# A change to a kernel

A Trainium2 kernel in raw Bass. Each change is traced through the code before it is run; then its result is given, and at the end why.

## The inputs

From the reference program:

~~~python
kernel_name = 'mk_gnn_resnorm_d2_gnn_r8_f751b6'
~~~

The reference program's inputs, by name, type and shape:

~~~text
x: float32 [6250, 128]
src: int32 [200000]
dst: int32 [200000]
edge_attr_128: float32 [200000, 128]
L0_gnn_Wq: float32 [8, 128, 16]
L0_gnn_Wk: float32 [8, 128, 16]
L0_gnn_Wv: float32 [8, 128, 16]
L0_gnn_Wke: float32 [8, 128, 16]
L0_gnn_Wve: float32 [8, 128, 16]
L0_gnn_gq: float32 [8, 16]
L0_gnn_bq: float32 [8, 16]
L0_gnn_gk: float32 [8, 16]
L0_gnn_bk: float32 [8, 16]
L0_gnn_gv: float32 [8, 16]
L0_gnn_bv: float32 [8, 16]
L0_gnn_gke: float32 [8, 16]
L0_gnn_bke: float32 [8, 16]
L0_gnn_gve: float32 [8, 16]
L0_gnn_bve: float32 [8, 16]
L0_gnn_relk_W: float32 [32, 16]
L0_gnn_relk_b: float32 [16]
L0_gnn_relk_g: float32 [16]
L0_gnn_relk_beta: float32 [16]
L0_gnn_relv_W: float32 [32, 16]
L0_gnn_relv_b: float32 [16]
L0_gnn_relv_g: float32 [16]
L0_gnn_relv_beta: float32 [16]
L0_gnn_z_W: float32 [16, 16]
L0_gnn_z_b: float32 [16]
L0_gnn_z_g: float32 [16]
L0_gnn_z_beta: float32 [16]
L1_gnn_W1: float32 [128, 128]
L1_gnn_b1: float32 [128]
L1_gnn_W2: float32 [128, 128]
L1_gnn_b2: float32 [128]
L1_gnn_W3: float32 [128, 128]
L1_gnn_b3: float32 [128]
~~~

## The kernel

This version passes the check below. Parts that the changes do not touch are left out, as marked.

~~~python
import concourse.bass as bass
import numpy as np
from concourse import mybir
F32 = mybir.dt.float32
I32 = mybir.dt.int32
F16 = mybir.dt.float16
BF16 = mybir.dt.bfloat16
ALU = mybir.AluOpType
ACT = mybir.ActivationFunctionType
AX = mybir.AxisListType.X
P = 128
WN = 64
ST = 8
SE = P * ST
NEG = -1.0e30
WD = 48
TN = 8
class Track:
    def __init__(self, sem, lag=None):
        self.sem, self.n, self.ops, self.seen, self.lag = sem, 0, [], {}, lag
    def wait(self, *tokens):
        for sem, val in tokens:
            if self.seen.get(sem.name, 0) < val:
                self.seen[sem.name] = val
                self.ops.append(lambda e, s=sem, v=val: e.wait_ge(s, v))
    def __call__(self, fn, *tokens):
        self.wait(*tokens)
        if self.lag is not None and self.n > self.lag:
            self.wait((self.sem, self.n - self.lag))
        self.n += 1
        self.ops.append(lambda e, s=self.sem: fn(e).then_inc(s, 1))
        return (self.sem, self.n)
    def raw(self, fn, *tokens):
        self.wait(*tokens)
        self.ops.append(fn)
    def now(self):
        return (self.sem, self.n)
class Slot:
    def __init__(self, sem):
        self.sem, self.n = sem, 0
    def dma(self, track, fn, *tokens):
        track.wait(*tokens)
        self.n += 16
        track.ops.append(lambda e: fn(e).then_inc(self.sem, 16))
        return (self.sem, self.n)
    def now(self):
        return (self.sem, self.n)
def gnn(nc, a, out, NW, NS, N):
    from contextlib import ExitStack
    NP = NW * P
    EP = NS * SE
    NC = NP + WN
    NB = EP // 64
    HD = 16
    with ExitStack() as ctx:
        arena = ctx.enter_context(nc.sbuf_tensor("arena", [P, 53100], F32))
        psum = ctx.enter_context(nc.psum_tensor("ps", [P, 8, 512], F32))
        kvp = nc.dram_tensor("kvp", [NP, 256], F32).ap()
        qtab = nc.dram_tensor("qtab", [NP, 136], F32).ap()
        qkd = nc.dram_tensor("qkd", [NB, 512], F32).ap()
        adj = nc.dram_tensor("adj", [P, (NP + P) * NW], BF16).ap()
        htab = [nc.dram_tensor(f"htab{i}", [NP, P], F32).ap() for i in range(3)]
        sem = lambda n: ctx.enter_context(nc.semaphore(n))
# ... lines 64 to 66 left out
        def slot(name):
            name = f"{name}_{phase[0]}"
            if name not in slots:
                slots[name] = Slot(sem("d_" + name))
            return slots[name]
# ... lines 72 to 74 left out
        q.V, q.A = Track(sem("s_dve"), 1), Track(sem("s_act"), 1)
        q.E, q.G, q.S = [Track(sem(f"s_{n}")) for n in ("pe", "pool", "sp")]
        allq = [q.V, q.A, q.E, q.G, q.S]
        kept = {}
        def join(new=""):
            q.V(lambda e: e.memset(mark[0:1, 8:9], 0.0), q.V.now())
            here = f"_{phase[0]}"
            ends = [t.now() for t in allq if t.n] + [s.now() for n, s in slots.items() if s.n and n.endswith(here)]
            for t in allq:
                t.wait(*ends)
            if new is not None:
                kept[phase[0]] = [(t.sem, t.n) for t in allq]
                phase[0] = new or len(kept)
                if phase[0] not in kept:
                    kept[phase[0]] = [(sem(f"s_{n}{phase[0]}"), 0) for n in ("dve", "act", "pe", "pool", "sp")]
                for t, (t.sem, t.n) in zip(allq, kept[phase[0]]):
                    pass
        def branch(i):
            held = []
            def enter(e):
                n = e.value_load(flags[0:1, i:i + 1], min_val=0, max_val=1)
                held.append(e.If(n > 0))
                held[-1].__enter__()
            for t in allq:
                t.ops.append(enter)
            def close():
                for t in allq:
                    t.ops.append(lambda e: held.pop().__exit__(None, None, None))
            return close
        top = [0]
        def mem(*shape, dt=F32, rows=P):
            n = int(np.prod(shape))
            o = top[0]
            top[0] += n
            assert top[0] <= 53100, top[0]
            ap = arena[0:rows, o:o + n]
            if dt is not F32:
                ap = ap.bitcast(dt)
            if len(shape) == 2:
                ap = ap.rearrange("p (a b) -> p a b", b=shape[1])
            if len(shape) == 3:
                ap = ap.rearrange("p (a b c) -> p a b c", b=shape[1], c=shape[2])
            return ap
        def bc(ap, n):
            return ap.unsqueeze(len(ap.shape)).to_broadcast(list(ap.shape) + [n])
        def mid(ap, n):
            return ap.unsqueeze(1).to_broadcast([ap.shape[0], n] + list(ap.shape[1:]))
        def heads(ap):
            return ap.rearrange("p (h d) -> p h d", d=HD)
        def TT(t, o, x, y, op, *w):
            return t(lambda e: e.tensor_tensor(o, x, y, op), *w)
        def TS(t, o, x, s1, s2, op0, op1, *w):
            if s2 is None:
                return t(lambda e: e.tensor_scalar(o, x, s1, None, op0), *w)
            return t(lambda e: e.tensor_scalar(o, x, s1, s2, op0, op1), *w)
        def RED(o, x, op, *w):
            return q.V(lambda e: e.tensor_reduce(o, x, AX, op), *w)
        def RCP(o, x, *w):
            return q.V(lambda e: e.reciprocal(o, x), *w)
        def AC(o, x, f, *w, bias=None, scale=1.0):
            if bias is None:
                return q.A(lambda e: e.activation(o, x, f, scale=scale), *w)
            return q.A(lambda e: e.activation(o, x, f, bias=bias, scale=scale), *w)
        def MM(o, l, r, *w, start=True, stop=True):
            return q.E(lambda e: e.matmul(o, l, r, start=start, stop=stop), *w)
        def TR(o, x, ident, *w):
            return q.E(lambda e: e.transpose(o, x, ident), *w)
        ident = mem(P)
        iota = mem(WN)
        ones = mem(P)
# ... lines 145 to 149 left out
        binfo = mem(NS, 2, dt=I32, rows=1)
# ... lines 151 to 171 left out
        v1 = q.V(lambda e: e.tensor_copy(binfo[:, :, 0], bl[:, 0, :]), d_in)
        v2 = TT(q.V, blf[:, 1, :], blf[:, 1, :], blf[:, 0, :], ALU.subtract, v)
        v2 = q.V(lambda e: e.tensor_copy(nx, blf[:, 1, :]), v2)
# ... lines 175 to 186 left out
        TK = mem(256)
        BK = mem(256)
# ... lines 189 to 207 left out
        def center(x, m, n, *w):
            v = RED(m, x, ALU.add, *w)
            v = TS(q.V, m, m, 1.0 / HD, None, ALU.mult, None, v)
            return TT(q.V, x, x, bc(m, HD), ALU.subtract, v)
# ... lines 212 to 215 left out
        BT = bdt.rearrange("p a d -> p (a d)")
        BB = bdb.rearrange("p a d -> p (a d)")
# ... lines 218 to 249 left out
        def nA(w):
            b = w % 2
            d = slot(f"xt{b}").dma(q.S, lambda e: e.dma_start(xt[:, b, :], a["xT"][:, w * P:(w + 1) * P]),
                                   *([hist["mm", w - 2]] if w > 1 else []))
            t = MM(psum[:, b, 0:384], xt[:, b, :], Wn, d, v_w5, *([hist["h", w - 2]] if w > 1 else []))
            hist["mm", w] = t
            s = AC(nsq[:, b, :], psum[:, b, 0:384], ACT.Square, t, *([hist["var", w - 2]] if w > 1 else []))
            r = RED(nva[:, b, :], heads(nsq[:, b, :]), ALU.add, s)
            hist["var", w] = r
            hist["sd", w] = AC(nsd[:, b, :], nva[:, b, :], ACT.Sqrt, r, m_eps, bias=epsL, scale=1.0 / HD)
# ... lines 260 to 277 left out
        def nC(w):
            b = w % 2
            for i in range(2):
                o = psum[:, 4 + b, i * P:(i + 1) * P]
                MM(o, nT[:, b, i * P:(i + 1) * P], BK[:, i * P:(i + 1) * P], hist["cT", w],
                   *([hist["kv", w - 2]] if w > 1 else []), stop=False)
                t = MM(o, ones[0:1, :], crow[:, i * P:(i + 1) * P], v_c, start=False)
            hist["mm2", w] = t
            c = AC(nkv[:, b, :], psum[:, 4 + b, 0:256], ACT.Copy, t,
                   *([slot(f"ko{b}").now()] if w > 1 else []))
            hist["kv", w] = c
            slot(f"ko{b}").dma(q.S, lambda e: e.dma_start(kvp[w * P:(w + 1) * P, :], nkv[:, b, :]), c)
# ... lines 290 to 299 left out
        top[0] = perm
        W = mem(512)
# ... lines 302 to 304 left out
        XB = 3
        xe = mem(XB, SE)
        GB = 3
# ... lines 308 to 322 left out
        oh = mem(2, ST, WN)
        dc = mem(ST)
        q.V.wait(v_w)
        V0 = q.V(lambda e: e.memset(acc, 0.0), v_w)
        V1 = q.V(lambda e: e.memset(accq, 0.0))
        V2 = q.V(lambda e: e.memset(vals, 1.0))
        xcnt = {}
        def val(b):
            return vals[:, b, :].rearrange("p (t f) -> p t f", f=265)
        regs = {}
        sx = {n: sem("x_" + n) for n in ("dve", "pe", "in", "act", "pt")}
        def init_regs(e, name):
            regs[name] = e.alloc_register("xc_" + name)
            e.reg_mov(regs[name], 0)
# ... lines 337 to 341 left out
        def pe_aggregate(s, parts, o_h, *w):
            b = s % 2
            for dst, lhs in parts[:-1]:
                for t in range(ST):
                    q.E.raw(lambda e, dst=dst, lhs=lhs, t=t: e.matmul(dst, lhs(t), o_h[:, t, :], start=t == 0, stop=t == ST - 1), *w)
            dst, lhs = parts[-1]
            for t in range(ST - 1):
                q.E.raw(lambda e, t=t: e.matmul(dst, lhs(t), o_h[:, t, :], start=t == 0, stop=False), *w)
            return q.E(lambda e: e.matmul(dst, lhs(ST - 1), o_h[:, ST - 1, :], start=False, stop=True))
        def pe_more(s, parts, o_h, sx):
            def f(e):
                n = e.value_load(binfo[0:1, s, 1:2], min_val=0, max_val=NP // WN)
                with e.If(n > 0), e.Fori(0, n) as i:
                    e.reg_add(regs["pe"], regs["pe"], 1)
                    e.wait_ge(sx["dve"], e.snap(regs["pe"], min_val=1, max_val=1 << 20))
                    last = None
                    for dst, lhs in parts:
                        for t in range(ST):
                            last = e.matmul(dst, lhs(t), o_h[:, t, :], start=t == 0, stop=t == ST - 1)
                    last.then_inc(sx["pe"], 1)
            q.E.raw(f)
        def dve_add(s, adds, o_h, dc, sx, *w):
            q.V.wait(*w)
            q.V.n += len(adds) + 2
            q_sem, done, na = q.V.sem, q.V.n - 1, len(adds)
            marks[0] = (marks[0] + 1) % 8
            m = marks[0]
            def f(e):
                n0 = e.value_load(binfo[0:1, s, 0:1], min_val=0, max_val=NP)
                for tgt, src in adds:
                    o = tgt(n0)
                    e.tensor_tensor(o, o, src, ALU.add).then_inc(q_sem, 1)
                e.tensor_copy(dc, dstrel[:, s, :]).then_inc(q_sem, 1)
                n = e.value_load(binfo[0:1, s, 1:2], min_val=0, max_val=NP // WN)
                e.reg_mov(regs["at"], n0)
                with e.If(n > 0), e.Fori(0, n) as i:
                    e.reg_add(regs["at"], regs["at"], WN)
                    at = e.snap(regs["at"], min_val=0, max_val=NP)
                    k = e.snap(regs["dve"], min_val=0, max_val=1 << 20)
                    ki = e.snap(regs["in"], min_val=0, max_val=1 << 20)
                    e.wait_ge(q_sem, done)
                    e.tensor_scalar(dc, dc, float(-WN), None, ALU.add).then_inc(sx["in"], 1)
                    e.wait_ge(sx["in"], ki + 1)
                    e.tensor_tensor(o_h, bc(dc, WN), mid(iota, ST), ALU.is_equal).then_inc(sx["dve"], 1)
                    e.wait_ge(sx["pe"], k + 1)
                    for tgt, src in adds:
                        o = tgt(at)
                        e.tensor_tensor(o, o, src, ALU.add).then_inc(sx["in"], 1)
                    e.wait_ge(sx["in"], ki + (1 + na))
                    e.reg_add(regs["dve"], regs["dve"], 1)
                    e.reg_add(regs["in"], regs["in"], 1 + na)
                e.memset(mark[0:1, m:m + 1], 0.0).then_inc(q_sem, 1)
            q.V.ops.append(f)
            return (q_sem, done + 1)
        H = {}
        def get(*k):
            return [H[k]] if k in H else []
        GR = ST // 2
        def load(s):
            b = s % XB
            d = slot(f"xe{b}").dma(q.S, lambda e: e.dma_start(xe[:, b, :], a["xe"][s]), *get("mm", s - XB, GR - 1))
            H["x", s] = d
        def gather(s):
            b = s % GB
            q.G.wait(*get("u", s - GB))
            for t in range(ST):
                ix = srci[:, s, t:t + 1]
                H["kg", s] = slot(f"kg{b}").dma(q.G, lambda e, t=t, ix=ix: e.indirect_dma_start(
                    kg[:, b, t, :], None, kvp, bass.IndirectOffsetOnAxis(ap=ix, axis=0)))
            q.G.wait(*get("qb", s - GB))
            for t in range(ST):
                ix = dsts[:, s, t:t + 1]
                H["qg", s] = slot(f"qg{b}").dma(q.G, lambda e, t=t, ix=ix: e.indirect_dma_start(
                    qg[:, b, t, :], None, qtab, bass.IndirectOffsetOnAxis(ap=ix, axis=0)))
        dsts = mem(NS, ST, dt=I32)
        d_ds = slot("dsts").dma(q.S, lambda e: e.dma_start(dsts, a["dst"].rearrange("p (s t) -> p s t", t=ST)))
        q.G.wait(d_ds)
        def grp(s, g):
            k = s * GR + g
            ps = psum[:, 2 * (k % 3):2 * (k % 3) + 2, :]
            for j in range(2):
                t = 2 * g + j
                H["mm", s, g] = MM(ps[:, j, :], xe[:, s % XB, t * P:(t + 1) * P], W, H["x", s], v_w,
                                   *get("tm", k - 3))
            b = k % 2
            H["sq", k] = AC(sq[:, b, :].rearrange("p (j f) -> p j f", j=2), ps[:, :, 0:256], ACT.Square, H["mm", s, g],
                            *get("va", k - 2))
        def grp1(k):
            H["va", k] = RED(va[:, k % 3, :], heads(sq[:, k % 2, :]), ALU.add, H["sq", k], *get("tm", k - 3))
        def grp2(k):
            b = k % 3
            H["sd", k] = AC(sd[:, b, :], va[:, b, :], ACT.Sqrt, H["va", k], *get("tm", k - 3), bias=epsL, scale=1.0 / HD)
        def grp3(k):
            s, g, b = k // GR, k % GR, k % 3
            ps = psum[:, 2 * (k % 3):2 * (k % 3) + 2, 256:512]
            r = RCP(va[:, b, :], sd[:, b, :], H["sd", k])
            o = tu[:, s % 2, 2 * g:2 * g + 2, :].rearrange("p j (h d) -> p j h d", d=HD)
            H["tm", k] = TT(q.V, o, ps.rearrange("p j (h d) -> p j h d", d=HD),
                            bc(va[:, b, :].rearrange("p (j h) -> p j h", j=2), HD), ALU.mult, r,
                            *get("sq2", s - 2))
        def sup1(s):
            b = s % 2
            u = tu[:, b, :, :]
            H["u", s] = TT(q.V, u, u, kg[:, s % GB, :, :], ALU.add, H["kg", s], H["tm", s * GR + GR - 1])
            H["sq2", s] = AC(sq2, u, ACT.Square, H["u", s], *get("va2", s - 1))
            H["pr", s] = TT(q.V, pr, u[:, :, 0:P], qg[:, s % GB, :, 0:P], ALU.mult, H["u", s], H["qg", s])
            H["qb", s] = q.V(lambda e: e.tensor_copy(c1, qg[:, s % GB, :, P:136]))
        def sup2(s):
            H["qr", s] = RED(qr, pr.rearrange("p t (h d) -> p t h d", d=HD), ALU.add, H["pr", s])
            H["va2", s] = RED(va2, sq2.rearrange("p t (h d) -> p t h d", d=HD), ALU.add, H["sq2", s], *get("sd2", s - 1))
            H["sd2", s] = AC(sd2, va2, ACT.Sqrt, H["va2", s], *get("r2", s - 1), bias=epsL, scale=1.0 / HD)
        def sup3(s):
            b = s % 2
            u = tu[:, b, :, :].rearrange("p t (h d) -> p t h d", d=HD)
            r = RCP(va2, sd2, H["sd2", s])
            H["r2", s] = r
            m = TT(q.V, qs[:, b, :, :], qr, va2[:, :, 0:8], ALU.mult, r, H["qr", s], *get("qo", s - 2), *get("q9", s - 2))
            m = TT(q.V, qs[:, b, :, :], qs[:, b, :, :], c1, ALU.add, m, H["qb", s])
            H["qo", s] = slot(f"qo{b}").dma(q.S, lambda e: e.dma_start(
                qkd[s * 16:(s + 1) * 16, :].rearrange("a (p f) -> (a p) f", f=64), qs[:, b, :, :]), m)
            H["q9", s] = AC(val(b)[:, :, 257:265], qs[:, b, :, :], ACT.Copy, m, V2, *get("add", s - 2))
            H["m2", s] = TT(q.V, c1, qs[:, b, :, :], va2[:, :, 8:16], ALU.mult, m)
        def sup4(s):
            b = s % 2
            u = tu[:, b, :, :].rearrange("p t (h d) -> p t h d", d=HD)
            BV = val(b)[:, :, P:256].rearrange("p t (h d) -> p t h d", d=HD)
            AV = val(b)[:, :, 0:P].rearrange("p t (h d) -> p t h d", d=HD)
            TT(q.V, BV, u[:, :, 8:16, :], bc(va2[:, :, 8:16], HD), ALU.mult, *get("ag", s - 2))
            TT(q.V, AV, u[:, :, 8:16, :], bc(c1, HD), ALU.mult, H["m2", s])
            H["oh", s] = TT(q.V, oh[:, b, :, :], bc(dstrel[:, s, :], WN), mid(iota, ST), ALU.is_equal)
        def agg_tile(e, s, t, o_h):
            return e.matmul(psum[0:WN, 6, 0:265], o_h[:, t, :], val(s % 2)[:, t, :], start=t == 0, stop=t == ST - 1)
        def turned(e, k):
            if k < 2:
                return e.transpose(psum[:, 7, k * WN:(k + 1) * WN], agS[:, k * P:(k + 1) * P], ident[0:WN, 0:WN])
            return e.transpose(psum[0:9, 7, 2 * WN:3 * WN], agS[:, 256:265], ident[0:WN, 0:WN])
        def agg(s, tiles):
            for t in tiles:
                H["ag", s] = q.E(lambda e, t=t: agg_tile(e, s, t, oh[:, s % 2, :, :]), H["oh", s], H["q9", s],
                                 *get("ev", s - 1))
        def evac(s):
            H["ev", s] = AC(agS, psum[0:WN, 6, 0:265], ACT.Copy, H["ag", s], *get("tr", s - 1))
        def tail(s):
# ... lines 485 to 499 left out
            def act_extra(e):
                n = e.value_load(binfo[0:1, s, 1:2], min_val=0, max_val=NP // WN)
                with e.If(n > 0), e.Fori(0, n) as i:
                    k = e.snap(regs["act"], min_val=0, max_val=1 << 20)
                    e.wait_ge(sx["pe"], k + 1)
                    e.activation(agS, psum[0:WN, 6, 0:265], ACT.Copy).then_inc(sx["act"], 1)
                    e.reg_add(regs["act"], regs["act"], 1)
            q.E.raw(pe_extra)
# ... lines 508 to 553 left out
        top[0] = perm
        W = mem(512)
# ... lines 556 to 562 left out
        top[0] = phase3
# ... lines 564 to 586 left out
        v1 = TS(q.V, b64, bf, 64.0, None, ALU.mult, None, v)
# ... lines 588 to 596 left out
        GW = 7
# ... lines 598 to 618 left out
        def masked(T, x, b0, b1, it, n, w0, gw, prev):
            m = mk[:, 0:gw, 0:n]
            m2 = mk2[:, 0:gw, 0:n]
            i_ = it.unsqueeze(1).to_broadcast([P, gw, n])
            v = T(lambda e: e.tensor_tensor(m, i_, bc(b0, n), ALU.is_ge), prev)
            v = T(lambda e: e.tensor_tensor(m2, i_, bc(b1, n), ALU.is_lt), v)
            v = T(lambda e: e.tensor_tensor(m, m, m2, ALU.mult), v)
            v = T(lambda e: e.tensor_scalar(m, m, -NEG, NEG, ALU.mult, ALU.add), v)
            x3 = x
            v = T(lambda e: e.tensor_tensor(x3, x3, bc(m, 8), ALU.add), v)
            return v
        rounds = {n: sem("l_" + n) for n in ("jo", "j2", "jo2")}
        def log_sum(w0):
# ... lines 632 to 643 left out
            X = ck[:, 0:gw, :].rearrange("p w (i h) -> p w i h", h=8)
            v = masked(q.V, X, b0, b1, iot2, 128, w0, gw, dk)
            XH = ck[:, 0:gw, :].rearrange("p w (i h) -> p w h i", h=8)
# ... lines 647 to 654 left out
            def pool_more(e, s_ld=s_ld, gw=gw):
                n = e.value_load(nbi[0:1, 0:1], min_val=0, max_val=NB)
                with e.If(n > 0), e.Fori(0, n) as j:
                    k = e.snap(regs["lg"], min_val=0, max_val=1 << 16)
                    e.wait_ge(s_lg, k + 1)
                    e.reg_add(regs["lg"], regs["lg"], 1)
                    for i in range(gw):
                        e.indirect_dma_start(ck[:, i, 0:512], None, qkd,
                                             bass.IndirectOffsetOnAxis(ap=bidx[:, i:i + 1], axis=0)).then_inc(s_ld, 16)
            def act_more(e, w0=w0, gw=gw):
                n = e.value_load(nbi[0:1, 0:1], min_val=0, max_val=NB)
                with e.If(n > 0), e.Fori(0, n) as j:
                    ki = e.snap(regs["la"], min_val=0, max_val=1 << 20)
                    e.wait_ge(s_lv, ki + (NSTEP - NTAIL))
                    e.reg_add(regs["la"], regs["la"], NSTEP)
                    e.activation(cr[:, 0:gw, :], cr[:, 0:gw, :], ACT.Exp).then_inc(s_la, 1)
                    e.activation(ck[:, 0:gw, 0:512], ck[:, 0:gw, 0:512], ACT.Exp).then_inc(s_la, 1)
            NSTEP, NTAIL = 17, 4
            def dve_more(e, s_ld=s_ld, sem_v=sem_v, done=done, w0=w0, gw=gw, b0=b0, b1=b1, bfw=bfw, m_=m_, s_=s_):
                n = e.value_load(nbi[0:1, 0:1], min_val=0, max_val=NB)
                X = ck[:, 0:gw, 0:512].rearrange("p w (i h) -> p w i h", h=8)
                XH = ck[:, 0:gw, 0:512].rearrange("p w (i h) -> p w h i", h=8)
# ... lines 677 to 681 left out
                with e.If(n > 0), e.Fori(0, n) as j:
                    k = e.snap(regs["lv"], min_val=0, max_val=1 << 16)
                    ki = e.snap(regs["li"], min_val=0, max_val=1 << 20)
                    def do(ins):
                        step[0] += 1
                        ins.then_inc(s_lv, 1)
                        e.wait_ge(s_lv, ki + step[0])
                    T = lambda fn, *w: do(fn(e))
# ... lines 690 to 710 left out
                    e.reg_add(regs["li"], regs["li"], NSTEP)
                e.tensor_scalar(iot2[:, WN:], iota, float(WN), None, ALU.add).then_inc(s_jo2, 1)
                e.wait_ge(s_jo2, w0 // GW + 1)
            q.G.raw(pool_more)
# ... lines 715 to 723 left out
        top[0] = phase3
# ... lines 725 to 754 left out
        def layer_norm_nodes(x, tmp, m, s, n, d, g, *w):
            v = RED(m, x, ALU.add, *w)
            v = TS(q.V, m, m, 1.0 / d, None, ALU.mult, None, v)
            v = TT(q.V, x, x, bc(m, d), ALU.subtract, v)
            t = AC(tmp, x, ACT.Square, v)
            v = RED(s, tmp, ALU.add, t)
            t = AC(s, s, ACT.Sqrt, v, bias=epsL, scale=1.0 / d)
            v = RCP(s, s, t)
            return TT(q.V, x, x, bc(s, d), ALU.mult, v)
        def post(gi):
# ... lines 765 to 767 left out
            F = gw * P
# ... lines 769 to 772 left out
            Z, T_ = z[:, b, 0:F], zt[:, b, 0:F]
            X = xn[:, b, 0:F]
# ... lines 775 to 778 left out
            L = lse[:, w0:w0 + gw, :].rearrange("p w h -> p (w h)")
            D = deg[:, w0:w0 + gw, :]
# ... lines 781 to 786 left out
            v = TT(q.V, c_.rearrange("p (w h) -> p w h", h=8), D[:, :, 1:9], c_.rearrange("p (w h) -> p w h", h=8), ALU.subtract, v)
            bz4 = bz.unsqueeze(1).to_broadcast([P, gw, P])
            c4 = c_.rearrange("p (w h) -> p w h", h=8)
            w3 = lambda x: x.rearrange("p (w f) -> p w f", f=P)
            for i in range(gw):
                v = TT(q.V, heads(T_[:, i * P:(i + 1) * P]), heads(bz), bc(c_[:, i * 8:i * 8 + 8], HD), ALU.mult, v, v_bz)
            v = TT(q.V, Z, Z, T_, ALU.add, v)
            v = TT(q.V, w3(Z), w3(Z), mid(zg_in[:, 0, :], gw), ALU.add, v)
            v = TS(q.V, Z, Z, 0.0, None, ALU.max, None, v)
            v = layer_norm_nodes(heads(Z), heads(T_), c_, hs[:, b, 0:gw * 8], gw * 8, HD, gi, v)
            v = TT(q.V, w3(Z), w3(Z), mid(zg_in[:, 1, :], gw), ALU.mult, v)
# ... lines 798 to 802 left out
        NG = -(-NW // g4)
        for gi in range(NG):
            post(gi)
        join()
        top[0] = perm
        wl = mem(3, P)
        bl_ = mem(3, P)
        h = mem(NW, P)
        conv0 = top[0]
        gt = mem(2, ST, P)
        ohh = mem(2, ST, WN)
        dc2 = mem(ST)
        xT2 = mem(2, P)
        accf = mem(NC)
        st16 = mem(WD * NW).bitcast(BF16).rearrange("p (b n) -> p b n", b=2)
        assert top[0] <= phase3
        HW = NW * 3 * P
        hp = arena[:, conv0:conv0 + HW // 2].bitcast(BF16)
        assert conv0 + HW // 2 <= phase3
        top[0] = x1s
        dis_ = mem(NW)
        tz = mem(2, g4 * P)
        ns = mem(2, g4)
        epn = mem(1)
        z1 = mem(1)
        prv = mem(NW, P)
        cur = mem(NW, P)
        BW = (WD + TN) * NW
        cur0 = top[0] - NW * P
        buf = arena[:, cur0:cur0 + 2 * BW].rearrange("p (b n) -> p b n", b=2)
        TW = TN * NW
        NT = NS * ST
        top[0] = max(top[0], cur0 + 2 * BW, cur0 - NW * P + 8 * NT + 2 * NS + 1 + max(TW, P) + 8)
        free0 = top[0]
        LO = mem(NT)
        KEY = mem(NT)
        tbi = mem(NT, dt=I32, rows=1)
        dsi = mem(NS, dt=I32, rows=1)
        ilo = mem(P // 2).bitcast(F16)
        ikey = mem(-(-TW // 2)).bitcast(F16)
        ohl = mem(2 * 4 * P // 2).bitcast(BF16).rearrange("p (b t n) -> p b t n", b=2, t=4)
        ohk = mem(2 * 4 * TW // 2).bitcast(BF16).rearrange("p (b t n) -> p b t n", b=2, t=4)
        AW = P * NW
        ablk = arena[:, free0:free0 + AW].bitcast(BF16).rearrange("p (b n) -> p b n", b=2)
        assert free0 + AW <= 53100
        s4 = slot("w3")
        for i in range(3):
            s4.dma(q.S, lambda e, i=i: e.dma_start(wl[:, i, :], a[f"W{i + 1}"]))
            d4 = s4.dma(q.S, lambda e, i=i: e.dma_start(bl_[:, i, :], a[f"b{i + 1}"].partition_broadcast(P)))
        top[0] = cur0 - NW * P
        si = mem(NT, dt=I32)
        di = mem(NT, dt=I32)
        df = mem(NT)
        tli = mem(2, NT, dt=I32, rows=1)
        tlf = mem(2, NT, rows=1)
        n0f = mem(NS + 1, rows=1)
        dsf = mem(NS, rows=1)
        w1 = mem(NT, rows=1)
        i4 = mem(max(TW, P))
        gm = mem(8)
        assert top[0] <= free0
        s5 = slot("adj")
        s5.dma(q.S, lambda e: e.dma_start(si, a["src2"]))
        s5.dma(q.S, lambda e: e.dma_start(di, a["dst2"]))
        s5.dma(q.S, lambda e: e.dma_start(tli[:, 0, :], a["ends2"][0:1, :]))
        s5.dma(q.S, lambda e: e.dma_start(tli[:, 1, :], a["ends2"][1:2, :]))
        d5 = s5.dma(q.S, lambda e: e.dma_start(i4, a["iota2"].partition_broadcast(P)))
        q.V(lambda e: e.tensor_copy(ilo, i4[:, 0:P]), d5)
        q.V(lambda e: e.tensor_copy(ikey[:, 0:TW], i4[:, 0:TW]))
        q.V(lambda e: e.memset(z1, 0.0))
        q.V(lambda e: e.tensor_copy(df, di))
        v = q.V(lambda e: e.tensor_single_scalar(di, si, P - 1, ALU.bitwise_and), q.V.now())
        q.V(lambda e: e.tensor_copy(LO, di), v)
        v = q.V(lambda e: e.tensor_single_scalar(di, si, 7, ALU.logical_shift_right), q.V.now())
        v = q.V(lambda e: e.tensor_copy(KEY, di), v)
        v = q.V(lambda e: e.scalar_tensor_tensor(KEY, df, float(NW), KEY, ALU.mult, ALU.add), v)
        vt_ = q.V(lambda e: e.tensor_copy(tlf, tli))
        for c0 in range(0, NT, 512):
            c1_ = min(NT, c0 + 512)
            t = MM(psum[:, (c0 // 512) % 8, 0:c1_ - c0], ones[0:1, :], tlf[:, 0, c0:c1_], vt_)
            v = q.V(lambda e, c0=c0, c1_=c1_: e.scalar_tensor_tensor(
                KEY[:, c0:c1_], psum[:, (c0 // 512) % 8, 0:c1_ - c0], -float(NW), KEY[:, c0:c1_], ALU.mult, ALU.add), t, v)
        v = q.V(lambda e: e.memset(n0f[:, NS:NS + 1], float(NP)))
        v = q.V(lambda e: e.tensor_copy(n0f[:, 0:NS], binfo[:, :, 0]))
        v1 = TT(q.V, dsf, n0f[:, 1:NS + 1], n0f[:, 0:NS], ALU.subtract, v)
        v2 = TT(q.V, w1, tlf[:, 1, :], tlf[:, 0, :], ALU.subtract)
        v = q.V(lambda e: e.tensor_reduce(gm[0:1, 0:1], w1, AX, ALU.max), v2)
        v = q.V(lambda e: e.tensor_reduce(gm[0:1, 1:2], dsf, AX, ALU.max), v)
        v = q.V(lambda e: e.tensor_reduce(gm[:, 4:5], deg[:, :, 0], AX, ALU.max))
        t = TR(psum[0:1, 7, 0:P], gm[:, 4:5], ident, v)
        v = q.V(lambda e: e.tensor_reduce(gm[0:1, 2:3], psum[0:1, 7, 0:P], AX, ALU.max), t)
        v = q.V(lambda e: e.tensor_scalar(gm[0:1, 0:1], gm[0:1, 0:1], float(TN), None, ALU.is_ge), v)
        v = q.V(lambda e: e.tensor_scalar(gm[0:1, 1:2], gm[0:1, 1:2], float(WD), None, ALU.is_ge), v)
        v = q.V(lambda e: e.tensor_scalar(gm[0:1, 2:3], gm[0:1, 2:3], 256.5, None, ALU.is_ge), v)
        v = q.V(lambda e: e.tensor_scalar(gm[0:1, 3:4], n0f[:, 0:1], 0.5, None, ALU.is_ge), v)
        v = q.V(lambda e: e.tensor_reduce(gm[0:1, 6:7], gm[0:1, 0:4], AX, ALU.max), v)
        v = q.V(lambda e: e.tensor_scalar(gm[0:1, 5:6], gm[0:1, 6:7], -1.0, 1.0, ALU.mult, ALU.add), v)
        v = q.V(lambda e: e.tensor_copy(flags, gm[0:1, 5:7]), v)
        TOP = float(WD * NW)
        v = TT(q.V, w1.rearrange("p (s t) -> p s t", t=ST), tlf[:, 0, :].rearrange("p (s t) -> p s t", t=ST),
               bc(n0f[:, 0:NS], ST), ALU.subtract, v)
        v = TS(q.V, w1, w1, float(NW), TOP, ALU.mult, ALU.min, v)
        v = q.V(lambda e: e.tensor_copy(tbi, w1), v)
        v = TS(q.V, dsf, dsf, float(NW), TOP, ALU.mult, ALU.min, v)
        v = q.V(lambda e: e.tensor_copy(dsi, dsf), v)
        join()
        q.V(lambda e: e.tensor_copy(cur, x1))
# ... lines 910 to 912 left out
        def convolution(layer):
            Hn = {}
            H = {}
            for w in range(NW):
# ... lines 917 to 919 left out
                pre = [Hn["m", w - 2]] if w > 1 else []
                c = AC(xT2[:, b, :], psum[:, b, 0:P], ACT.Copy, t, *pre)
                Hn["c", w] = c
                pre = [Hn["h", w - 2]] if w > 1 else []
                t = MM(psum[:, 2 + b, 0:P], xT2[:, b, :], wl[:, layer, :], c, *pre)
                Hn["m", w] = t
                v = TS(q.V, h[:, w, :], psum[:, 2 + b, 0:P], dis[:, w:w + 1], None, ALU.mult, None, t)
                Hn["h", w] = v
                dh = slot("ho").dma(q.S, lambda e, w=w: e.dma_start(htab[layer][w * P:(w + 1) * P, :], h[:, w, :]), v)
            q.V(lambda e: e.memset(accf, 0.0))
            join("g" if layer == 0 else "d")
            def by_edges(build):
# ... lines 932 to 935 left out
                def fetch(s):
                    b = s % 2
                    q.G.wait(*get2("add", s - 2))
                    for t in range(ST):
                        ix = srci[:, s, t:t + 1]
                        H["g", s] = slot(f"g{b}").dma(q.G, lambda e, t=t, ix=ix: e.indirect_dma_start(
                            gt[:, b, t, :], None, htab[layer], bass.IndirectOffsetOnAxis(ap=ix, axis=0)))
                def get2(*k):
                    return [H[k]] if k in H else []
                def parts1(s):
                    b = s % 2
                    return [(psum[:, b, 0:WN], lambda t: gt[:, b, t, :])]
                B = {}
                getb = lambda *k: [B[k]] if k in B else []
                def marked(k):
                    b = k % 2
                    for j in range(4):
                        c = 4 * k + j
                        q.V(lambda e, j=j, c=c: e.tensor_scalar(ohl[:, b, j, :], ilo, LO[:, c:c + 1], None, ALU.is_equal),
                            *getb("mm", 4 * k - 5))
                        v = q.V(lambda e, j=j, c=c: e.tensor_scalar(ohk[:, b, j, :], ikey[:, 0:TW], KEY[:, c:c + 1], None, ALU.is_equal))
                        B["oh", c] = v
                def produced(k):
                    b = k % 2
                    for j in range(4):
                        c = 4 * k + j
                        B["mm", c] = q.E(lambda e, j=j, c=c: e.matmul(
                            psum[:, 2 + c % 6, 0:TW], ohl[:, b, j, :], ohk[:, b, j, :], start=True, stop=True),
                            B["oh", c], *getb("sum", c - 6))
                def summed(k):
                    s, half = k // 2, k % 2
                    if half == 0:
                        v = q.A(lambda e: e.activation(buf[:, s % 2, :], z1.to_broadcast([P, BW]), ACT.Copy),
                                *getb("carry", s - 1), *getb("sum", 8 * s - 9))
                        if s:
                            q.V.wait(v, B["sum", 8 * s - 1])
                            def carry(e):
                                at = e.value_load(dsi[0:1, s - 1:s], min_val=0, max_val=WD * NW)
                                return e.tensor_copy(buf[:, s % 2, 0:NW], buf[:, (s - 1) % 2, bass.ds(at, NW)])
                            v = q.V(carry)
                            B["carry", s] = v
                        B["zero"] = v
                    v = B["zero"]
                    for j in range(4):
                        c = 4 * k + j
                        def add(e, c=c):
                            at = e.value_load(tbi[0:1, c:c + 1], min_val=0, max_val=WD * NW)
                            o = buf[:, s % 2, bass.ds(at, TW)]
                            return e.tensor_tensor(o, o, psum[:, 2 + c % 6, 0:TW], ALU.add)
                        v = B["sum", c] = q.V(add, v, B["mm", c])
                def written(s):
                    b = s % 2
                    v = B["cast", s] = q.A(lambda e: e.activation(st16[:, b, :], buf[:, b, 0:WD * NW], ACT.Copy),
                                           B["sum", 8 * s + 7], *getb("out", s - 2))
                    q.S.wait(*getb("out", s - 1))
                    def put(e):
                        at = e.value_load(binfo[0:1, s, 0:1], min_val=0, max_val=NP)
                        return e.dma_start(adj[:, bass.ds(at * NW, WD * NW)], st16[:, b, :])
                    B["out", s] = slot("adj").dma(q.S, put, v)
                for s in range(NS + 1):
                    if s < NS:
                        b = s % 2
                        fetch(s)
                        if build:
                            for j in range(2):
                                marked(2 * s + j)
                                if s + j:
                                    summed(2 * s + j - 1)
                                    if j == 0:
                                        written(s - 1)
                                produced(2 * s + j)
                        v = TT(q.V, ohh[:, b, :, :], bc(dstrel[:, s, :], WN), mid(iota, ST), ALU.is_equal, *get2("ag", s - 2))
                        if s >= 1:
                            pe_more(s - 1, parts1(s - 1), ohh[:, (s - 1) % 2, :, :], sxl)
# ... lines 1010 to 1012 left out
                    if s >= 1:
                        b = (s - 1) % 2
                        H["add", s - 1] = dve_add(s - 1, [(lambda n: accf[:, bass.ds(n, WN)], psum[:, b, 0:WN])],
                                                   ohh[:, b, :, :], dc2, sxl, H["ag", s - 1], *get2("add", s - 2))
                if build:
                    summed(2 * NS - 1)
                    written(NS - 1)
                join("k" if layer == 0 else "k2")
            def by_nodes():
                H3 = hp.rearrange("p (w c f) -> p w c f", c=3, f=P)
                v = q.V(lambda e: e.tensor_copy(H3[:, :, 0, :], h))
                v = TT(q.V, cur, h, H3[:, :, 0, :], ALU.subtract, v)
                v = q.V(lambda e: e.tensor_copy(H3[:, :, 1, :], cur), v)
                v = TT(q.V, cur, cur, H3[:, :, 1, :], ALU.subtract, v)
                v_h = q.V(lambda e: e.tensor_copy(H3[:, :, 2, :], cur), v)
                def block(w, done):
                    b = w % 2
                    d = slot(f"ab{b}").dma(q.S, lambda e: e.dma_start(ablk[:, b, :], adj[:, w * P * NW:(w + 1) * P * NW]),
                                           *get3("mm", w - 2))
                    A = ablk[:, b, :].rearrange("p (n c) -> p n c", c=NW)
                    for c in range(NW):
                        t = q.E(lambda e, c=c: e.matmul(psum[:, w % 8, 0:3 * P], A[:, :, c], hp[:, c * 3 * P:(c + 1) * 3 * P],
                                                        start=c == 0, stop=c == NW - 1), d, v_h, *done)
                    N3["mm", w] = t
                    return t
                N3 = {}
                get3 = lambda *k: [N3[k]] if k in N3 else []
                return block
            def after(block):
                for gi in range(NG):
                    w0 = gi * g4
                    gw = min(g4, NW - w0)
                    b = gi % 2
                    F = gw * P
                    Z = tz[:, b, 0:F].rearrange("p (w f) -> p w f", f=P)
# ... lines 1048 to 1058 left out
                    Hn["t", gi] = v
                    v = TT(q.V, Z, Z, bc(dis[:, w0:w0 + gw], P), ALU.mult, v)
                    v = TT(q.V, Z, Z, mid(bl_[:, layer, :], gw), ALU.add, v, d4)
                    c = cur[:, w0:w0 + gw, :]
# ... lines 1063 to 1105 left out
        def _(e):
            for f in q.S.ops:
                f(e)
        @block.gpsimd
        def _(e):
            for f in q.G.ops:
                f(e)
        @block.scalar
        def _(e):
            for f in q.A.ops:
                f(e)
        @block.vector
        def _(e):
            for f in q.V.ops:
                f(e)
        @block.tensor
        def _(e):
            for f in q.E.ops:
                f(e)
def layout(inp):
    c = np.ascontiguousarray
    g = {k: np.asarray(v) for k, v in inp.items()}
    N, E = g["x"].shape[0], g["src"].shape[0]
    NW, NS = -(-N // P), -(-E // SE)
    NP, EP = NW * P, NS * SE
    r = {}
    x = np.zeros((NP, P), np.float32)
    x[:N] = g["x"]
    r["x"], r["xT"] = x, c(x.T)
    e = np.zeros((EP, P), np.float32)
    e[:E] = g["edge_attr_128"]
    r["xe"] = c(e.reshape(NS, P, ST, P).transpose(0, 3, 2, 1)).reshape(NS, P, SE)
    src = np.zeros(EP, np.int32)
    src[:E] = g["src"]
    dst = (N + np.minimum(np.maximum(np.arange(EP) - E, 0) * max(NP - N, 1) // max(EP - E, 1), max(NP - N - 1, 0))).astype(np.int32)
    dst[:E] = g["dst"]
    spread = lambda v: c(v.reshape(NS, P, ST).transpose(1, 0, 2)).reshape(P, NS * ST)
    r["src"], r["dst"] = spread(src), spread(dst)
    r["src2"], r["dst2"] = c(src.reshape(NS * ST, P).T), c(dst.reshape(NS * ST, P).T)
    r["ends2"] = c(np.stack([dst[0::P], dst[P - 1::P]]))
    r["iota2"] = np.arange(max(TN * NW, P), dtype=np.float32)
    r["ends"] = c(np.stack([dst.reshape(NS, SE)[:, 0], dst.reshape(NS, SE)[:, -1]]))
    for n in ("Wq", "Wk", "Wv", "Wke", "Wve"):
        r[n] = c(g["L0_gnn_" + n].transpose(1, 0, 2)).reshape(P, P)
    def blocks(w):
        o = np.zeros((P, P), np.float32)
        for h in range(8):
            o[16 * h:16 * h + 16, 16 * h:16 * h + 16] = w
        return o
    tile = lambda v: np.tile(v, 8).reshape(1, P)
    L = lambda n: g["L0_gnn_" + n]
    for n in ("relk", "relv"):
        r[n + "_top"], r[n + "_bot"] = blocks(L(n + "_W")[:16]), blocks(L(n + "_W")[16:])
        r[n + "_b"] = tile(L(n + "_b"))
    r["cols"] = c(np.stack([L(n).reshape(P) for n in ("gke", "gve", "gk", "gv", "bke", "bve", "bk", "bv")], 1))
    r["relv_cols"] = c(np.stack([np.tile(L("relv_g"), 8), np.tile(L("relv_beta"), 8)], 1))
    r["gq"], r["bq"] = L("gq").reshape(P), L("bq").reshape(P)
    r["relk_g"], r["relk_beta"] = np.tile(L("relk_g"), 8), np.tile(L("relk_beta"), 8)
    r["zw"] = blocks(L("z_W"))
    for n in ("z_b", "z_g", "z_beta"):
        r[n] = np.tile(L(n), 8)
    for i in "123":
        r["W" + i], r["b" + i] = g["L1_gnn_W" + i], g["L1_gnn_b" + i]
    r["ident"] = np.eye(P, dtype=np.float32)
    r["iota"] = np.arange(WN, dtype=np.float32)
    return r, NW, NS, N
def kernel(**inputs):
    import concourse.bacc as bacc
    from concourse.bass_utils import run_bass_kernel_spmd
    r, NW, NS, N = layout(inputs)
    nc = bacc.Bacc("TRN2", target_bir_lowering=False, num_devices=1)
    a = {n: nc.dram_tensor("in_" + n, list(v.shape), mybir.dt.from_np(v.dtype), kind="ExternalInput").ap()
         for n, v in r.items()}
    out = nc.dram_tensor("out", [N, P], F32, kind="ExternalOutput").ap()
    gnn(nc, a, out, NW, NS, N)
    res = run_bass_kernel_spmd(nc, [{"in_" + n: v for n, v in r.items()}], core_ids=[0])
    return res.results[0]["out"]
~~~

## The check

Each version is built for the chip and then run in the instruction-level simulator with its race detector on. The run must end, and the outputs must be finite and agree with the reference within bounds. A version can fail by a data race, a semaphore race, a deadlock, NaN or inf, wrong values, a read of memory that it has not written, or a refusal by the build. The simulator fills memory that was never written with NaN and refuses most reads of bytes that still belong to an earlier tile.

## Change 1, to the kernel above

~~~diff
--- before.py
+++ after.py
@@ -13,8 +13,7 @@
 ST = 8
 SE = P * ST
 NEG = -1.0e30
-WD = 48
-TN = 8
+WD = 40
 class Track:
     def __init__(self, sem, lag=None):
         self.sem, self.n, self.ops, self.seen, self.lag = sem, 0, [], {}, lag
@@ -827,21 +826,19 @@
         z1 = mem(1)
         prv = mem(NW, P)
         cur = mem(NW, P)
-        BW = (WD + TN) * NW
         cur0 = top[0] - NW * P
-        buf = arena[:, cur0:cur0 + 2 * BW].rearrange("p (b n) -> p b n", b=2)
-        TW = TN * NW
+        BK_ = 10 * NW
+        TW = WD * NW
+        ohk = arena[:, cur0:cur0 + 2 * TW].bitcast(BF16).rearrange("p (b n) -> p b n", b=4)
         NT = NS * ST
-        top[0] = max(top[0], cur0 + 2 * BW, cur0 - NW * P + 8 * NT + 2 * NS + 1 + max(TW, P) + 8)
+        top[0] = max(top[0], cur0 + 2 * TW, cur0 - NW * P + 3 * NT + 2 * NS + 1 + max(TW, P) + 8)
         free0 = top[0]
         LO = mem(NT)
         KEY = mem(NT)
-        tbi = mem(NT, dt=I32, rows=1)
         dsi = mem(NS, dt=I32, rows=1)
         ilo = mem(P // 2).bitcast(F16)
         ikey = mem(-(-TW // 2)).bitcast(F16)
-        ohl = mem(2 * 4 * P // 2).bitcast(BF16).rearrange("p (b t n) -> p b t n", b=2, t=4)
-        ohk = mem(2 * 4 * TW // 2).bitcast(BF16).rearrange("p (b t n) -> p b t n", b=2, t=4)
+        ohl = mem(4 * P // 2).bitcast(BF16).rearrange("p (b n) -> p b n", b=4)
         AW = P * NW
         ablk = arena[:, free0:free0 + AW].bitcast(BF16).rearrange("p (b n) -> p b n", b=2)
         assert free0 + AW <= 53100
@@ -853,19 +850,14 @@
         si = mem(NT, dt=I32)
         di = mem(NT, dt=I32)
         df = mem(NT)
-        tli = mem(2, NT, dt=I32, rows=1)
-        tlf = mem(2, NT, rows=1)
         n0f = mem(NS + 1, rows=1)
         dsf = mem(NS, rows=1)
-        w1 = mem(NT, rows=1)
         i4 = mem(max(TW, P))
         gm = mem(8)
         assert top[0] <= free0
         s5 = slot("adj")
         s5.dma(q.S, lambda e: e.dma_start(si, a["src2"]))
         s5.dma(q.S, lambda e: e.dma_start(di, a["dst2"]))
-        s5.dma(q.S, lambda e: e.dma_start(tli[:, 0, :], a["ends2"][0:1, :]))
-        s5.dma(q.S, lambda e: e.dma_start(tli[:, 1, :], a["ends2"][1:2, :]))
         d5 = s5.dma(q.S, lambda e: e.dma_start(i4, a["iota2"].partition_broadcast(P)))
         q.V(lambda e: e.tensor_copy(ilo, i4[:, 0:P]), d5)
         q.V(lambda e: e.tensor_copy(ikey[:, 0:TW], i4[:, 0:TW]))
@@ -876,33 +868,23 @@
         v = q.V(lambda e: e.tensor_single_scalar(di, si, 7, ALU.logical_shift_right), q.V.now())
         v = q.V(lambda e: e.tensor_copy(KEY, di), v)
         v = q.V(lambda e: e.scalar_tensor_tensor(KEY, df, float(NW), KEY, ALU.mult, ALU.add), v)
-        vt_ = q.V(lambda e: e.tensor_copy(tlf, tli))
-        for c0 in range(0, NT, 512):
-            c1_ = min(NT, c0 + 512)
-            t = MM(psum[:, (c0 // 512) % 8, 0:c1_ - c0], ones[0:1, :], tlf[:, 0, c0:c1_], vt_)
-            v = q.V(lambda e, c0=c0, c1_=c1_: e.scalar_tensor_tensor(
-                KEY[:, c0:c1_], psum[:, (c0 // 512) % 8, 0:c1_ - c0], -float(NW), KEY[:, c0:c1_], ALU.mult, ALU.add), t, v)
-        v = q.V(lambda e: e.memset(n0f[:, NS:NS + 1], float(NP)))
-        v = q.V(lambda e: e.tensor_copy(n0f[:, 0:NS], binfo[:, :, 0]))
-        v1 = TT(q.V, dsf, n0f[:, 1:NS + 1], n0f[:, 0:NS], ALU.subtract, v)
-        v2 = TT(q.V, w1, tlf[:, 1, :], tlf[:, 0, :], ALU.subtract)
-        v = q.V(lambda e: e.tensor_reduce(gm[0:1, 0:1], w1, AX, ALU.max), v2)
+        vn = q.V(lambda e: e.memset(n0f[:, NS:NS + 1], float(NP)))
+        vn = q.V(lambda e: e.tensor_copy(n0f[:, 0:NS], binfo[:, :, 0]))
+        t = MM(psum[:, 0, 0:NS], ones[0:1, :], n0f[:, 0:NS], vn)
+        K3 = KEY.rearrange("p (s t) -> p s t", t=ST)
+        q.V(lambda e: e.scalar_tensor_tensor(K3, bc(psum[:, 0, 0:NS], ST), -float(NW), K3, ALU.mult, ALU.add), t, v)
+        v = TT(q.V, dsf, n0f[:, 1:NS + 1], n0f[:, 0:NS], ALU.subtract, vn)
         v = q.V(lambda e: e.tensor_reduce(gm[0:1, 1:2], dsf, AX, ALU.max), v)
         v = q.V(lambda e: e.tensor_reduce(gm[:, 4:5], deg[:, :, 0], AX, ALU.max))
         t = TR(psum[0:1, 7, 0:P], gm[:, 4:5], ident, v)
         v = q.V(lambda e: e.tensor_reduce(gm[0:1, 2:3], psum[0:1, 7, 0:P], AX, ALU.max), t)
-        v = q.V(lambda e: e.tensor_scalar(gm[0:1, 0:1], gm[0:1, 0:1], float(TN), None, ALU.is_ge), v)
         v = q.V(lambda e: e.tensor_scalar(gm[0:1, 1:2], gm[0:1, 1:2], float(WD), None, ALU.is_ge), v)
         v = q.V(lambda e: e.tensor_scalar(gm[0:1, 2:3], gm[0:1, 2:3], 256.5, None, ALU.is_ge), v)
         v = q.V(lambda e: e.tensor_scalar(gm[0:1, 3:4], n0f[:, 0:1], 0.5, None, ALU.is_ge), v)
-        v = q.V(lambda e: e.tensor_reduce(gm[0:1, 6:7], gm[0:1, 0:4], AX, ALU.max), v)
+        v = q.V(lambda e: e.tensor_reduce(gm[0:1, 6:7], gm[0:1, 1:4], AX, ALU.max), v)
         v = q.V(lambda e: e.tensor_scalar(gm[0:1, 5:6], gm[0:1, 6:7], -1.0, 1.0, ALU.mult, ALU.add), v)
         v = q.V(lambda e: e.tensor_copy(flags, gm[0:1, 5:7]), v)
-        TOP = float(WD * NW)
-        v = TT(q.V, w1.rearrange("p (s t) -> p s t", t=ST), tlf[:, 0, :].rearrange("p (s t) -> p s t", t=ST),
-               bc(n0f[:, 0:NS], ST), ALU.subtract, v)
-        v = TS(q.V, w1, w1, float(NW), TOP, ALU.mult, ALU.min, v)
-        v = q.V(lambda e: e.tensor_copy(tbi, w1), v)
+        TOP = float((WD - 1) * NW)
         v = TS(q.V, dsf, dsf, float(NW), TOP, ALU.mult, ALU.min, v)
         v = q.V(lambda e: e.tensor_copy(dsi, dsf), v)
         join()
@@ -947,63 +929,42 @@
                     return [(psum[:, b, 0:WN], lambda t: gt[:, b, t, :])]
                 B = {}
                 getb = lambda *k: [B[k]] if k in B else []
-                def marked(k):
-                    b = k % 2
-                    for j in range(4):
-                        c = 4 * k + j
-                        q.V(lambda e, j=j, c=c: e.tensor_scalar(ohl[:, b, j, :], ilo, LO[:, c:c + 1], None, ALU.is_equal),
-                            *getb("mm", 4 * k - 5))
-                        v = q.V(lambda e, j=j, c=c: e.tensor_scalar(ohk[:, b, j, :], ikey[:, 0:TW], KEY[:, c:c + 1], None, ALU.is_equal))
-                        B["oh", c] = v
-                def produced(k):
-                    b = k % 2
-                    for j in range(4):
-                        c = 4 * k + j
-                        B["mm", c] = q.E(lambda e, j=j, c=c: e.matmul(
-                            psum[:, 2 + c % 6, 0:TW], ohl[:, b, j, :], ohk[:, b, j, :], start=True, stop=True),
-                            B["oh", c], *getb("sum", c - 6))
-                def summed(k):
-                    s, half = k // 2, k % 2
-                    if half == 0:
-                        v = q.A(lambda e: e.activation(buf[:, s % 2, :], z1.to_broadcast([P, BW]), ACT.Copy),
-                                *getb("carry", s - 1), *getb("sum", 8 * s - 9))
-                        if s:
-                            q.V.wait(v, B["sum", 8 * s - 1])
-                            def carry(e):
-                                at = e.value_load(dsi[0:1, s - 1:s], min_val=0, max_val=WD * NW)
-                                return e.tensor_copy(buf[:, s % 2, 0:NW], buf[:, (s - 1) % 2, bass.ds(at, NW)])
-                            v = q.V(carry)
-                            B["carry", s] = v
-                        B["zero"] = v
-                    v = B["zero"]
-                    for j in range(4):
-                        c = 4 * k + j
-                        def add(e, c=c):
-                            at = e.value_load(tbi[0:1, c:c + 1], min_val=0, max_val=WD * NW)
-                            o = buf[:, s % 2, bass.ds(at, TW)]
-                            return e.tensor_tensor(o, o, psum[:, 2 + c % 6, 0:TW], ALU.add)
-                        v = B["sum", c] = q.V(add, v, B["mm", c])
+                def counted(s):
+                    for j in range(ST):
+                        c = s * ST + j
+                        q.V(lambda e, c=c: e.tensor_scalar(ohl[:, c % 4, :], ilo, LO[:, c:c + 1], None, ALU.is_equal),
+                            *getb("mm", c - 4))
+                        v = q.V(lambda e, c=c: e.tensor_scalar(ohk[:, c % 4, :], ikey[:, 0:TW], KEY[:, c:c + 1], None, ALU.is_equal))
+                        for k in range(4):
+                            B["mm", c] = q.E(lambda e, c=c, j=j, k=k: e.matmul(
+                                psum[:, 4 + k, 0:BK_], ohl[:, c % 4, :], ohk[:, c % 4, k * BK_:(k + 1) * BK_],
+                                start=j == 0, stop=j == ST - 1), v, *getb("cast", s - 1))
+                def narrowed(s):
+                    B["cast", s] = q.A(lambda e: e.activation(st16[:, s % 2, :].rearrange("p (k n) -> p k n", k=4),
+                                                              psum[:, 4:8, 0:BK_], ACT.Copy),
+                                       B["mm", s * ST + ST - 1], *getb("out", s - 2), *getb("carry", s - 1))
                 def written(s):
-                    b = s % 2
-                    v = B["cast", s] = q.A(lambda e: e.activation(st16[:, b, :], buf[:, b, 0:WD * NW], ACT.Copy),
-                                           B["sum", 8 * s + 7], *getb("out", s - 2))
+                    v = B["cast", s]
+                    if s:
+                        def carry(e):
+                            at = e.value_load(dsi[0:1, s - 1:s], min_val=0, max_val=(WD - 1) * NW)
+                            o = st16[:, s % 2, 0:NW]
+                            return e.tensor_tensor(o, o, st16[:, (s - 1) % 2, bass.ds(at, NW)], ALU.add)
+                        v = B["carry", s] = q.V(carry, v, *getb("carry", s - 1))
                     q.S.wait(*getb("out", s - 1))
                     def put(e):
                         at = e.value_load(binfo[0:1, s, 0:1], min_val=0, max_val=NP)
-                        return e.dma_start(adj[:, bass.ds(at * NW, WD * NW)], st16[:, b, :])
+                        return e.dma_start(adj[:, bass.ds(at * NW, WD * NW)], st16[:, s % 2, :])
                     B["out", s] = slot("adj").dma(q.S, put, v)
                 for s in range(NS + 1):
                     if s < NS:
                         b = s % 2
                         fetch(s)
                         if build:
-                            for j in range(2):
-                                marked(2 * s + j)
-                                if s + j:
-                                    summed(2 * s + j - 1)
-                                    if j == 0:
-                                        written(s - 1)
-                                produced(2 * s + j)
+                            counted(s)
+                            if s:
+                                written(s - 1)
+                            narrowed(s)
                         v = TT(q.V, ohh[:, b, :, :], bc(dstrel[:, s, :], WN), mid(iota, ST), ALU.is_equal, *get2("ag", s - 2))
                         if s >= 1:
                             pe_more(s - 1, parts1(s - 1), ohh[:, (s - 1) % 2, :, :], sxl)
@@ -1015,7 +976,6 @@
                         H["add", s - 1] = dve_add(s - 1, [(lambda n: accf[:, bass.ds(n, WN)], psum[:, b, 0:WN])],
                                                    ohh[:, b, :, :], dc2, sxl, H["ag", s - 1], *get2("add", s - 2))
                 if build:
-                    summed(2 * NS - 1)
                     written(NS - 1)
                 join("k" if layer == 0 else "k2")
             def by_nodes():
@@ -1142,8 +1102,7 @@
     spread = lambda v: c(v.reshape(NS, P, ST).transpose(1, 0, 2)).reshape(P, NS * ST)
     r["src"], r["dst"] = spread(src), spread(dst)
     r["src2"], r["dst2"] = c(src.reshape(NS * ST, P).T), c(dst.reshape(NS * ST, P).T)
-    r["ends2"] = c(np.stack([dst[0::P], dst[P - 1::P]]))
-    r["iota2"] = np.arange(max(TN * NW, P), dtype=np.float32)
+    r["iota2"] = np.arange(max(WD * NW, P), dtype=np.float32)
     r["ends"] = c(np.stack([dst.reshape(NS, SE)[:, 0], dst.reshape(NS, SE)[:, -1]]))
     for n in ("Wq", "Wk", "Wv", "Wke", "Wve"):
         r[n] = c(g["L0_gnn_" + n].transpose(1, 0, 2)).reshape(P, P)
~~~

### Trace

1. Inventory of the diff.
   - Constants: `WD` goes from 48 to 40 and `TN` disappears.
   - Memory plan: `buf` and `BW` go. `ohk` becomes four bf16 slots at `cur0`, `TW = WD * NW`, `BK_ = 10 * NW`. `tbi`, `tli`, `tlf` and `w1` go, and `ohl` becomes four slots.
   - Setup: `KEY` is rebased per supertile through a matmul into bank 0, `gm` loses column 0, and `TOP` becomes `(WD - 1) * NW`.
   - Build: `marked`, `produced` and `summed` are replaced by `counted` and `narrowed`, over PSUM banks 4 to 7. `written` gains the carry.
   - Host: `ends2` goes and `iota2` grows.

2. Do the new shapes fit? `ohk` takes `2 * TW` = 80·NW words from `cur0`, and `cur` there has 128·NW words, so it stays inside `cur`. The scratch list is `si`, `di`, `df` (3·NT), `n0f` and `dsf` (2·NS+1), `i4` (max(TW,P)) and `gm` (8). That is exactly the new `max` term, so `assert top[0] <= free0` holds. After `free0`, the old `ikey` and `ohk` took 4·NW + 32·NW words; `ikey` now takes 20·NW and `ohl` shrinks, so growth is negative.

3. Does any value exceed what its type or bank can hold? A bank holds 512 fp32, so `BK_` = 10·NW needs NW ≤ 51. `ikey` is F16, exact for integers to 2048, and 40·51 = 2040. Both limits coincide at NW = 51. NW is not worked out here. Tiles `h`, `prv`, `cur`, `x1`, `ablk` at 128·NW each plus `hp` at 192·NW give 832·NW ≤ 53100, so NW ≤ 63, before the permanent tables. A bad NW cannot be shown from these lines. The lowered `WD` matches this limit: 48·NW would need NW ≤ 42.

4. Is the new `KEY` right? It starts as dst·NW + (src>>7). `MM(psum[:, 0, 0:NS], ones[0:1, :], n0f[:, 0:NS], vn)` puts n0 of each supertile on all partitions, and `K3` subtracts NW·n0[s] across the eight tiles. `bc` gives [P, NS, ST], the shape of `K3`. One input is PSUM and the other SBUF, which the Trainium skill allows for VectorE (at most one tensor input from PSUM). The instruction waits on `t` and on `v`, the previous write of `KEY`. The variable `v` is then rebound, but `join()` orders later readers.

5. Is the new setup chain ordered? `vn` is the copy after the memset of `n0f`, so `dsf` waits for both. The reduction into `gm[0:1, 1:2]` waits for `dsf`. `gm[0:1, 1:4]` reads columns 1, 2 and 3, each written by an `is_ge`, and waits on the last one. Column 0 is now unwritten and unread. `TS(dsf, ...)` follows the `flags` copy. Closed.

6. Window arithmetic. When `flags` selects the node path, every dsf ≤ 39, so a dst of supertile s lies between n0[s] and n0[s+1], offset ≤ 39, and KEY < 40·NW = TW. Otherwise a key matches no column and the count is merely zero; `branch` exists to choose the edge path then, though its call sites are left out. The removed `w1` flag guarded a per-tile width of 8, which no longer exists.

7. `counted(0)` by hand. c=0 to 3 have no `mm` wait. `ohl` slot c, then `ohk` slot c, are written on V; the four matmuls wait on `v`, the later token, and so cover both. c=4 writes slot 0 after `getb("mm", 0)`, the last of tile 0's four matmuls, and PE matmuls complete in program order. The `ohk` write follows that same wait on V. The first overwrite of `cur` comes after `join("g" ...)`, and the old `buf` overwrote the same start of `cur`.

8. PSUM groups. Four groups are open at once, but in banks 4, 5, 6 and 7, one each; `start=j == 0` clears only its own bank. The printed edge aggregation uses `psum[:, b, 0:WN]`, banks 0 and 1. For s=1 each matmul waits on `cast` 0, so ScalarE's read of `psum[:, 4:8, 0:BK_]` has ended. `narrowed` waits on `mm` of tile 7, the last matmul issued into bank 7, and so covers banks 4 to 6. No collision follows.

9. `st16` reuse, trips 0 to 3.
   - s=0: `cast` 0 fills slot 0.
   - s=1: `written(0)` sends it, and `cast` 1 fills slot 1.
   - s=2: `written(1)` adds `st16[0][at]` into slot 1 after `cast` 1, then put 1 waits on the carry and on out 0. `cast` 2 overwrites slot 0 after out 0 and carry 1, its only readers.
   - s=3: `written(2)` reads slot 1, including carry 1, with an explicit `getb("carry", 1)`. `cast` 3 waits on out 1 and carry 2.
   - At the end, `written(NS - 1)` follows the loop with its cast already queued.
   Each reader and writer pair has a wait, and puts to overlapping `adj` columns are serial through `getb("out", s - 1)`.

10. Is the carry sum correct? Column block dsf·NW of window s-1 is node n0[s], the first block of window s. With dsf = 0 the block is the first one, which already holds the earlier carry, so totals chain. `at` ≤ 39·NW, so `[at, at+NW)` ends at 40·NW or before. Counts stay within 256 through the degree flag, and bf16 holds those exactly. An elementwise bf16 add in SBUF is a legal VectorE operation. Windows are contiguous when every dsf < 40 and n0[0] = 0, so no `adj` column that is read lacks a write. The last put reaches (NP+40)·NW, inside `(NP + P) * NW`.

11. Can the queues lock? V in iteration s: the `ohl` write for c waits on `mm` c-4, an earlier PE instruction of the same or preceding iteration. PE's `mm` of s waits on `cast` s-1, which needs `mm` of s-1, out s-3 and carry s-2. Carry s-2 sits on V after `counted(s-1)` and before `counted(s)`, and needs `cast` s-2. `pe_more(s-1)` comes on PE after `counted(s)`; its partner `dve_add(s-1)` follows V's `counted(s)` and the carry. The carry of s-1 needs `cast` s-1 only, which is earlier on ACT. No cycle appears. Lines 1010 to 1012 are left out.

12. Left-over names. `TN`, `buf`, `tbi`, `ends2` and `BW` have no printed use left; `z1` is written and unread. By_edges' opening and after's middle are partly left out, so a hidden use cannot be ruled out, but none is shown.

13. Weighing. No fault was reached. The riskiest access is the carry's read and write of `st16` beside the cast and the outgoing DMA. It is closed by `B["mm", s * ST + ST - 1], *getb("out", s - 2), *getb("carry", s - 1)`. What remains is NW above 51, which would break the bank and F16 limits together. The forecast is a pass.

Verdict before the run: it passes the check (chance of passing: 86 in 100).

### Result

The version passed the check.

## Why change 1 passed

A near version failed with a data race:

~~~text
RaceCondition: Single-core race (core 0)
WRITE(arena) without proper synchronization with prior op READ(arena) which is DVE instruction #6543, but this WRITE is only synchronized with DVE instructions through #6542.
Prior Instruction I-75025 : DVE TensorTensor out=[dt.bfloat16@arena_set+44002:[[106200, 128], [1, 49]]] in=[dt.bfloat16@arena_set+44002:[[106200, 128], [1, 49]], dt.bfloat16@arena_set:R[DVE_tmp_75030][[106200, 128], [1, 49]]] op=AluOpType.add  update:S[s_dveg]++1
[cut]
~~~

From that version to this one:

~~~diff
--- before.py
+++ after.py
@@ -940,7 +940,8 @@
                                 psum[:, 4 + k, 0:BK_], ohl[:, c % 4, :], ohk[:, c % 4, k * BK_:(k + 1) * BK_],
                                 start=j == 0, stop=j == ST - 1), v, *getb("cast", s - 1))
+                def narrowed(s):
                     B["cast", s] = q.A(lambda e: e.activation(st16[:, s % 2, :].rearrange("p (k n) -> p k n", k=4),
                                                               psum[:, 4:8, 0:BK_], ACT.Copy),
-                                       B["mm", c], *getb("out", s - 2), *getb("carry", s - 1))
+                                       B["mm", s * ST + ST - 1], *getb("out", s - 2), *getb("carry", s - 1))
                 def written(s):
                     v = B["cast", s]
@@ -964,4 +965,5 @@
                             if s:
                                 written(s - 1)
+                            narrowed(s)
                         v = TT(q.V, ohh[:, b, :, :], bc(dstrel[:, s, :], WN), mid(iota, ST), ALU.is_equal, *get2("ag", s - 2))
                         if s >= 1:
~~~

The weakest place is `st16`'s two slots. The carry of s-1 reads slot s%2 (`st16[:, (s - 1) % 2, ...]` with s-1 for s), and the cast of s overwrites that slot. The guard is `*getb("carry", s - 1)` in `narrowed`.

`getb` looks in `B` while the instruction lists are being built, and returns an empty list when the key is absent. In this version `counted(s)`, `written(s - 1)` and `narrowed(s)` run in that order, so `B["carry", s - 1]` exists and the wait is emitted.

The near version has the same `getb` text, but its cast sat inside `counted(s)`, before `written(s - 1)`. The key was absent and the wait vanished. The message fits: a bf16 DVE add, 49 wide, whose read is DVE #6543, against a write synchronized only through #6542. Likely #6542 is the last `ohk` write of `counted(s)`, reached through `mm`, and #6543 the carry; the writer is cut from the message but is likely the cast.

The deciding rule, a wait only on tokens that already exist, comes from the code; the message shows its effect. The width 49 gives NW = 49, so `BK_` is 490 of 512 fp32 and F16 keys stay below 1960.

On a chip. No chip run of this version is shown, and a pass in the simulator leaves that open.

The trace in hindsight. Step 9 decided it: it ran the trips in emission order and had `cast` 2 follow "out 0 and carry 1", likely the kind of pair in the near version's message, which names only the carry. It did not say that a missing key silently drops the wait.

Step 11 is false in "The carry of s-1 needs `cast` s-1 only": `written` also passes `*getb("carry", s - 1)`, so for s-1 it also waits on the carry of s-2, an earlier instruction on the same queue; the no-cycle conclusion stands.

The open doubt of step 3 is settled by the 49-wide operand: NW is 49, under its limit of 51. The unseen lines of steps 11 and 12 hid nothing that failed the check.

To carry over. When waits come from a table of tokens filled while the code is emitted, check that each looked-up token is created before the lookup in emission order, because a missing key here yields no wait and no error.
